# A change to a kernel

A Trainium2 kernel in Tile. Each change is traced through the code before it is run; then its result is given, and at the end why.

## The inputs

From the reference program:

~~~python
kernel_name = 'mk_xattn_seq_d2_seqx_r2_b4c051'
~~~

The reference program's inputs, by name, type and shape:

~~~text
x: float32 [4, 1024, 512]
ctx_1024: float32 [4, 64, 512]
L0_xattn_Wq_s: float32 [16, 512, 32]
L0_xattn_bq_s: float32 [16, 32]
L0_xattn_Wk_s: float32 [16, 512, 32]
L0_xattn_bk_s: float32 [16, 32]
L0_xattn_Wv_s: float32 [16, 512, 32]
L0_xattn_bv_s: float32 [16, 32]
L0_xattn_W1: float32 [512, 512]
L0_xattn_b1: float32 [512]
L0_xattn_g1: float32 [512]
L0_xattn_be1: float32 [512]
L0_xattn_Wq_c: float32 [16, 512, 32]
L0_xattn_bq_c: float32 [16, 32]
L0_xattn_Wk_c: float32 [16, 512, 32]
L0_xattn_bk_c: float32 [16, 32]
L0_xattn_Wv_c: float32 [16, 512, 32]
L0_xattn_bv_c: float32 [16, 32]
L0_xattn_W2: float32 [512, 512]
L0_xattn_b2: float32 [512]
L0_xattn_g2: float32 [512]
L0_xattn_be2: float32 [512]
L0_xattn_g3: float32 [512]
L0_xattn_be3: float32 [512]
L0_xattn_Wf1: float32 [512, 2048]
L0_xattn_bf1: float32 [2048]
L0_xattn_Wf2: float32 [2048, 512]
L0_xattn_bf2: float32 [512]
L1_xattn_Wt: float32 [512, 512]
L1_xattn_bt: float32 [512]
L1_xattn_Wv: float32 [512, 512]
L1_xattn_bv: float32 [512]
L1_xattn_Wg: float32 [512, 1024]
L1_xattn_bg: float32 [512]
L1_xattn_gamma: float32 [512]
L1_xattn_beta: float32 [512]
~~~

## The kernel

This version passes the check below. Parts that the changes do not touch are left out, as marked.

~~~python
import math
from contextlib import ExitStack
import concourse.bass as bass
import concourse.tile as tile
from concourse import mybir
from concourse._compat import with_exitstack
from concourse.masks import make_identity
F32 = mybir.dt.float32
FR = mybir.dt.float32r
AF = mybir.ActivationFunctionType
ALU = mybir.AluOpType
AX = mybir.AxisListType
PSUM = bass.MemoryType.PSUM
DRAM = bass.MemoryType.DRAM
P = 128
B, T, C, H = 4, 1024, 512, 16
DH = C // H
S = 64
FF = 4 * C
NC = C // P
NF = FF // P
TG = 512
NJ = TG // P
NG = T // TG
NT = T // P
HG = P // DH
EPS = 1e-5
QSCALE = math.sqrt(DH)
# ... lines 29 to 34 stand in the diff
ROWS = ["b1", "b2", "bv_c", "bf2", "gamma", "beta", "bg", "bv1"]
def raw(ap):
    return ap.bitcast(F32)
@with_exitstack
def decoder_then_fusion(ctx: ExitStack, tc: tile.TileContext, x, ctxT, cols, rows,
                        Wq_s, Wk_s, Wv_s, W1, Wq_c, Wk_c, Wv_c, W2, Wf1, Wf2,
                        Wt, WvT, WgT, out):
    nc = tc.nc
    const = ctx.enter_context(tc.tile_pool(name="const", reuse_waits="tile", bufs=1))
    small = ctx.enter_context(tc.tile_pool(name="small", reuse_waits="tile", bufs=8))
    dram = ctx.enter_context(tc.tile_pool(name="dram", bufs=1, space=DRAM))
    def chunks(w):
        return w.rearrange("(c p) n -> p c n", p=P)
    def load_row(pool, name, eng=None):
        i = ROWS.index(name)
        t = pool.tile([P, C], F32, tag=f"row_{name}", name=f"row_{name}")
        (eng or nc.scalar).dma_start(t, rows[i : i + 1, :].to_broadcast([P, C]))
        return t
    def split(hi, lo, src, uid, lo_eng=None):
        nc.scalar.copy(hi, src)
        (lo_eng or nc.vector).tensor_tensor(lo, src, hi, ALU.subtract)
    def split_biased(hi, lo, src, bias):
        nc.scalar.activation(hi, src, AF.Identity, bias=bias)
        nc.vector.scalar_tensor_tensor(lo, src, bias, hi, ALU.add, ALU.subtract)
    def load_split(pool, stage, w, name, sign=1.0, eng=None, tag="stage", width=C):
        k, n = w.shape[0] // P, w.shape[1]
        hi = pool.tile([P, k, n], FR, tag=f"{name}_hi", name=f"{name}_hi")
        lo = pool.tile([P, k, n], FR, tag=f"{name}_lo", name=f"{name}_lo")
        for c in range(k):
            for m in range(0, n, C):
                st = stage.tile([P, width], F32, tag=tag, name=f"st_{name}_{c}_{m}")[:, :C]
                (eng or nc.sync).dma_start(st, chunks(w)[:, c, m : m + C])
                at = slice(m, m + C)
                nc.scalar.activation(hi[:, c, at], st, AF.Copy, scale=sign)
                if sign == 1.0:
                    nc.vector.tensor_tensor(lo[:, c, at], st, hi[:, c, at], ALU.subtract)
                else:
                    nc.vector.scalar_tensor_tensor(lo[:, c, at], st, sign, hi[:, c, at],
                                                   ALU.mult, ALU.subtract)
        return hi, lo
    def products(ps, a, b, n_terms, a_at, b_at, extra=None):
        last = n_terms - 1
        for c in range(n_terms):
            for k, (i, j) in enumerate(((0, 0), (0, 1), (1, 0))):
                nc.tensor.matmul(ps, a_at(a[i], c), b_at(b[j], c), start=c == 0 and k == 0,
                                 stop=extra is None and c == last and k == 2)
        if extra is not None:
            nc.tensor.matmul(ps, extra[0], extra[1], start=False, stop=True)
    def product_steps(psum_of, a, b, a_at, b_at, width, end):
        held = {}
        def step(c):
            if c == 0:
                held["ps"] = psum_of()
            for k, (i, j) in enumerate(((0, 0), (0, 1), (1, 0))):
                nc.tensor.matmul(held["ps"], a_at(a()[i], c), b_at(b()[j], c),
# ... lines 90 to 96 stand in the diff
        streams = [s for s in streams if s]
        left = [sum(t for t, _ in s) or 1 for s in streams]
        total, at = list(left), [0] * len(streams)
        while any(i < len(s) for i, s in zip(at, streams)):
            k = min((k for k in range(len(streams)) if at[k] < len(streams[k])),
                    key=lambda k: (1 - left[k] / total[k]) / speed[k])
            t, f = streams[k][at[k]]
            if sooner[k]:
                with tc.high_priority(offset=sooner[k]):
                    f()
            else:
                f()
            left[k] -= t
            at[k] += 1
    ident = const.tile([P, P], F32, tag="ident", name="ident")
    make_identity(nc, ident)
    ident_r = const.tile([P, P], FR, tag="ident_r", name="ident_r")
# ... lines 114 to 119 left out
    for i, name in enumerate(("bq_s", "bq_c")):
        nc.vector.tensor_scalar(nbq[:, i * NC : (i + 1) * NC],
                                colv[:, COL_AT[name] : COL_AT[name] + NC], -1.0, None, ALU.mult)
    def col(name, c):
        at = COL_AT[name] + c
        return colv[:, at : at + 1]
    def moments(src, uid):
        stats = small.tile([P, nc.vector.BN_STATS_DIM], F32, tag="stats", name=f"stats_{uid}")
        nc.vector.bn_stats(stats, src)
# ... lines 129 to 134 left out
    def normalise(dst, src, uid):
        mean, rstd = moments(src, uid)
        nc.vector.tensor_scalar(dst, src, mean, rstd, ALU.subtract, ALU.mult)
    def normalised_T(parts, tiles, g, be, uid, new_psum):
        for c in range(NC):
            tp = new_psum(f"tpn_{uid}_{c}")
            for j, t in enumerate(tiles):
                nc.tensor.transpose(tp[:, j * P : (j + 1) * P], t[:, c * P : (c + 1) * P], ident)
            nc.scalar.activation(tp, tp, AF.Identity, bias=col(be, c), scale=col(g, c))
            split(parts[0][:, c, :], parts[1][:, c, :], tp, f"{uid}_{c}")
    groups = [(b, n) for b in range(B) for n in range(NG)]
    def dram_tiles(name, keys, shape):
        return {k: dram.tile(shape, F32, tag=f"{name}_{'_'.join(map(str, k))}",
                             name=f"{name}_{'_'.join(map(str, k))}") for k in keys}
    q_dram, k_dram = (dram_tiles(f"{w}d", [(b, n, g) for b, n in groups for g in range(NC)],
                                 [2 * DH, HG * TG]) for w in "qk")
    v_dram = dram_tiles("vd", [(b,) for b in range(B)], [P, NT, C])
    av_dram = dram_tiles("avd", [(b, n, g) for b, n in groups for g in range(NC)], [P, TG])
    den_dram = dram_tiles("dend", groups, [H, TG])
    inv_dram = dram_tiles("invd", groups, [H, TG])
    tiles_all = [(b, i) for b in range(B) for i in range(NT)]
# ... lines 156 to 158 left out
    side_dram = dram.tile([3, B, C], F32, tag="side_d", name="side_d")
    gate_bias_dram = dram.tile([1, C], F32, tag="gb_d", name="gb_d")
    agree0_dram = dram.tile([1, B], F32, tag="a0_d", name="a0_d")
    kc_dram = dram.tile([P, NC * B * S], F32, tag="kc_d", name="kc_d")
    vc_dram = dram.tile([B * S, C], F32, tag="vc_d", name="vc_d")
    def setup(psum, rows_pool, stage_pool):
# ... lines 165 to 170 left out
        def halve(pool, name, tag=None):
            parts = [pool.tile([P, NC, C], FR, tag=f"{tag or name}{k}", name=f"{name}{k}") for k in range(2)]
            for c in range(NC):
                split(parts[0][:, c], parts[1][:, c], held[name][:, c], f"{name}_{c}")
            held[name] = parts
        def halve_small(name, src):
            shape = [P, NC, src.shape[-1]]
            parts = [rows_pool.tile(shape, FR, tag=f"{name}{k}", name=f"{name}{k}") for k in range(2)]
            nc.vector.tensor_copy(parts[0], src)
            nc.vector.tensor_tensor(parts[1], src, parts[0], ALU.subtract)
            held[name] = parts
        def put(ps, m, bias, dst, uid):
# ... lines 183 to 187 left out
            nc.sync.dma_start(dst, out_row[:m])
        def across(a, m, w, bias, dst, uid):
            return product_steps(lambda: psum(f"psp_{uid}")[:m], lambda: held[a], lambda: held[w],
                                 lambda t, c: t[:, c, :], lambda t, c: t[:, c, :], C,
                                 lambda ps: put(ps, m, bias, dst, uid))
        def across_raw(a, m, w, bias, dst, uid):
            def step(c):
                if c == 0:
                    held["ps"] = psum(f"psp_{uid}")[:m]
                nc.tensor.matmul(held["ps"], held[a][:, c, :], held[w][:, c, :], start=c == 0, stop=c == NC - 1)
                if c == NC - 1:
                    put(held["ps"], m, bias, dst, uid)
            return [(4 * C, lambda c=c: step(c)) for c in range(NC)]
        def matrix(pool):
            def loads():
                load("wt", Wt)
                load("wgt", WgT[:C])
                row("bg")
                row("bv1")
                row("bv_c")
                bt = rows_pool.tile([P, NC, 1], F32, tag="bt", name="bt")
                nc.vector.tensor_copy(bt.rearrange("p c n -> p (c n)"), colv[:, COL_AT["bt"] : COL_AT["bt"] + NC])
                halve_small("bt", bt)
# ... lines 211 to 215 left out
            def merged(ps, o):
                parts = [rows_pool.tile([P, C], FR, tag=f"wm{k}", name=f"wm{k}_{o}") for k in range(2)]
                split(parts[0], parts[1], ps, f"wm_{o}")
                for k in range(2):
                    nc.sync.dma_start(wm_dram[:, k, o], raw(parts[k]))
            steps = [(0, loads), (0, split_loads)]
            for o in range(NC):
                steps += product_steps(lambda o=o: psum(f"pm_{o}"), lambda: held["wt"], lambda: held["wgt"],
                                       lambda w, c, o=o: w[:, c, o * P : (o + 1) * P],
                                       lambda w, c: w[:, c, :], C, lambda ps, o=o: merged(ps, o))
            return steps + across("bt", 1, "wgt", "bg", gate_bias_dram, "b")
        def context(pool):
            def load_context():
                held["kcT"] = pool.tile([P, NC, B * S], F32, tag="kcT", name="kcT_a")
                held["ct"] = [pool.tile([P, NC, B * S], FR, tag=f"ct{k}", name=f"ct{k}") for k in range(2)]
                held["pooled"] = rows_pool.tile([P, NC, B], F32, tag="pooled", name="pooled")
                for c in range(NC):
                    st = rows_pool.tile([P, C], F32, tag="side", name=f"st_ct_{c}", bufs=2)[:, : B * S]
                    nc.scalar.dma_start(st, ctxT[c * P : (c + 1) * P, :])
                    split(held["ct"][0][:, c], held["ct"][1][:, c], st, f"ct_{c}")
                    nc.vector.tensor_reduce(held["pooled"][:, c], st.rearrange("p (b s) -> p b s", s=S),
                                            AX.X, ALU.add)
                nc.vector.tensor_scalar(held["pooled"], held["pooled"], 1.0 / S, None, ALU.mult)
            def weight(name, w):
                parts = [pool.tile([P, NC, C], FR, tag=f"w{k}", name=f"{name}{k}") for k in range(2)]
                for c in range(NC):
                    st = rows_pool.tile([P, C], F32, tag="side", name=f"st_{name}_{c}", bufs=2)
                    nc.scalar.dma_start(st, chunks(w)[:, c])
                    split(parts[0][:, c], parts[1][:, c], st, f"{name}_{c}")
                held[name] = parts
            def keys(ps, g):
# ... lines 247 to 249 left out
            steps = [(0, load_context), (0, lambda: weight("wkc", Wk_c))]
            for g in range(NC):
                steps += product_steps(
                    lambda g=g: psum(f"pkc_{g}")[:, : B * S], lambda: held["wkc"], lambda: held["ct"],
                    lambda w, c, g=g: w[:, c, g * P : (g + 1) * P], lambda t, c: t[:, c, :], B * S,
                    lambda ps, g=g: keys(ps, g))
            steps.append((0, lambda: weight("wvc", Wv_c)))
            for i in range(B * S // P):
                steps += product_steps(
# ... lines 259 to 261 left out
            return steps
        def vision():
            def project():
                ps = psum("pvp")
                for o in range(NC):
                    for c in range(NC):
                        nc.tensor.matmul(ps[:, o * B : (o + 1) * B], held["wvT"][:, c, o * P : (o + 1) * P],
                                         held["pooled"][:, c, :], start=c == 0, stop=c == NC - 1)
                vpT = rows_pool.tile([P, NC, B], F32, tag="vpT", name="vpT")
                for o in range(NC):
                    nc.vector.tensor_scalar(vpT[:, o, :], ps[:, o * B : (o + 1) * B], col("bv1", o), None,
                                            ALU.add)
                held["vpT"] = vpT
            def constant():
                ps = psum("pag0")
                for c in range(NC):
                    nc.tensor.matmul(ps[:1, :B], col("bt", c), held["vpT"][:, c, :], start=c == 0,
                                     stop=c == NC - 1)
                agree0 = rows_pool.tile([1, B], F32, tag="agree0", name="agree0")
                nc.vector.tensor_copy(agree0, ps[:1, :B])
                nc.sync.dma_start(agree0_dram, agree0)
            steps = [(16, project)] + across_raw("pooled", B, "wvT", "bv1", side_dram[0], "v")
            steps.append((0, lambda: load("wt", Wt)))
            steps += across_raw("vpT", B, "wgv", None, side_dram[1], "g") + [(16, constant)]
            return steps + across_raw("vpT", B, "wt", None, side_dram[2], "a")
        return matrix, context, vision
    def self_attention(ph):
        QST, KST = 3, 4
        STACK_ORDER = ["qs2", "ks0", "ks1", "qs0", "qs1", "ks2", "ks3"]
        stacks = {}
        for w in STACK_ORDER:
            stk = ph.enter_context(tc.tile_pool(name=f"stk_{w}", reuse_waits="tile", bufs=1))
# ... lines 294 to 304 stand in the diff
        xp = fronts_of.enter_context(tc.tile_pool(name="xp_a", reuse_waits="tile", bufs=4))
# ... lines 306 to 312 stand in the diff
                                fill=MASKED, base=0, pattern=[[-1, P]], channel_multiplier=1)
        reach = cst.tile([P, P], F32, tag="reach", name="reach")
        nc.gpsimd.memset(reach, -FAR)
        nc.gpsimd.affine_select(out=reach, in_=reach, compare_op=ALU.is_ge, fill=FAR, base=0,
                                pattern=[[1, P]], channel_multiplier=-1)
        ones = cst.tile([P, DH], F32, tag="ones", name="ones")
        nc.gpsimd.memset(ones, 1.0)
        KS, KM = 3 * DH, 3 * DH + 2
        q_stacks = [stacks[f"qs{i}"] for i in range(QST)]
        k_stacks = [stacks[f"ks{i}"] for i in range(KST)]
# ... lines 323 to 330 stand in the diff
            hs = []
            def load(j):
                i = n * NJ + j
                t = xp.tile([P, C], F32, tag="x", name=f"x_{b}_{i}")
                nc.sync.dma_start(t, x[b, i * P : (i + 1) * P, :])
                normalise(t, t, f"{uid}_{j}")
                hs.append(t)
            def turn():
                parts = [xnp.tile([P, NC, TG], FR, tag=f"xn{n}_{k}", name=f"xn{k}_{uid}") for k in range(2)]
# ... lines 340 to 345 stand in the diff
            t = wp.tile([P, 2, NC, w], FR, tag=f"w{w}", name=f"w{which}_{i}", bufs=None if w == P else 1)
            if (which, i) in slices:
                nc.sync.dma_start(raw(t), slices[which, i])
                return t
            src, sign = sources[which]
            st = ptp.tile([P, 2, TG], F32, tag="pT", name=f"st_{which}_{i}")
            st = st.rearrange("p a b -> p (a b)")[:, : NC * w].rearrange("p (c n) -> p c n", c=NC)
            nc.sync.dma_start(st, chunks(src)[:, :, i * w : (i + 1) * w])
            nc.scalar.activation(t[:, 0], st, AF.Copy, scale=sign)
            nc.vector.scalar_tensor_tensor(t[:, 1], st, sign, t[:, 0], ALU.mult, ALU.subtract)
            slices[which, i] = dram.tile([P, 2, NC, w], F32, tag=f"w{which}{i}", name=f"w{which}{i}")
            nc.sync.dma_start(slices[which, i], raw(t))
            return t
        ws = {}
        def values(b, n, half):
            def load():
                if n == 0:
                    ws["v"] = weight_slice("v", half, C // 2)
            def end(ps, j):
                v = outp.tile([P, C // 2], F32, tag="vout", name=f"vout_{b}_{n}_{half}_{j}")
                nc.scalar.copy(v, ps)
                nc.sync.dma_start(v_dram[b,][:, n * NJ + j, half * (C // 2) : (half + 1) * (C // 2)], v)
            steps = [(0, load)]
            for j in range(NJ):
                steps += product_steps(
                    lambda j=j: psum(f"pv_{b}_{n}_{half}_{j}")[:, : C // 2],
                    lambda: xn[b, n], lambda: [ws["v"][:, 0], ws["v"][:, 1]],
                    lambda a, c, j=j: a[:, c, j * P : (j + 1) * P], lambda w, c: w[:, c, :], C // 2,
                    lambda ps, j=j: end(ps, j))
            return steps
        def project(b, n, g):
            steps = []
            for which, to in (("k", k_dram), ("q", q_dram)):
                def load(which=which):
                    if n == 0:
                        ws[which, g] = weight_slice(which, g, P)
                def end(ps, which=which, to=to):
                    parts = [qkp.tile([P, TG], FR, tag=f"part{k}", name=f"{which}{k}_{b}_{n}_{g}")
# ... lines 384 to 406 stand in the diff
                    slot = k_held.index(key)
                else:
                    slot = next(i for i in order if k_held[i] not in used)
                    k_held[slot] = key
                    stack, src = raw(k_stacks[slot]), k_dram[b, m, g]
                    flat = stack.rearrange("p r t -> p (r t)")
                    nc.sync.dma_start(flat[DH : 3 * DH], src)
                    nc.sync.dma_start(flat[:DH], src[:DH])
# ... lines 415 to 440 stand in the diff
                    nc.vector.tensor_reduce(dst, sc, AX.X, ALU.min)
# ... lines 442 to 459 stand in the diff
            for k in range(2):
# ... lines 461 to 482 stand in the diff
                    k = min(m, 2)
                    at = (r + i) % 2
# ... lines 485 to 563 stand in the diff
                pieces.append(matrix(late_pool("matrix")))
            elif u == first_late + 1:
                close_late()
                pieces.append(context(late_pool("context")))
# ... lines 568 to 578 stand in the diff
            close_late()
    def cross_attention(ph):
        def pool(name, bufs=1, **kw):
            return ph.enter_context(tc.tile_pool(name=f"{name}_x", bufs=bufs, reuse_waits="tile", **kw))
        w1p, rowp, hp, wqp, xnp, wts = pool("w1"), pool("row"), pool("hp", 4), pool("wq"), pool("xn"), pool("wts")
        sap, avp, xp = pool("sa", side="right"), pool("av", 2, side="right"), pool("xp", 12, side="right")
        ps_mm = ph.enter_context(tc.tile_pool(name="ps_mm_x", reuse_waits="tile", bufs=3, space=PSUM))
        ps_tp = ph.enter_context(tc.tile_pool(name="ps_tp_x", reuse_waits="tile", bufs=1, space=PSUM))
        ps_av = ph.enter_context(tc.tile_pool(name="ps_av_x", reuse_waits="tile", bufs=2, space=PSUM))
        ps_sc = ph.enter_context(tc.tile_pool(name="ps_sc_x", reuse_waits="tile", bufs=2, space=PSUM))
        def psum(name):
            return ps_mm.tile([P, TG], F32, tag="mm", name=name)
        w1 = load_split(w1p, xp, W1, "w1", tag="x")
        b1, b2 = load_row(rowp, "b1"), load_row(wts, "b2")
        big = ph.enter_context(tc.tile_pool(name="big_x", reuse_waits="tile", bufs=1))
        ptp = ph.enter_context(tc.tile_pool(name="pt_x", reuse_waits="tile", bufs=3))
        def parts_of(name, uid, bufs=1):
            pool = {"qT": big, "sa": sap, "xn": xnp}[name]
            return [pool.tile([P, NC, TG], FR, tag=f"{name}{k}", name=f"{name}{k}_{uid}", bufs=bufs)
                    for k in range(2)]
        sas, state = {}, {}
        def self_parts(b, n):
            uid = f"x{b}_{n}"
            flat = "h (a t) -> (h a) t"
            def invert():
                dens = small.tile([P, H * TG // P], F32, tag="dens", name=f"dens_{uid}", bufs=2)
                nc.sync.dma_start(dens, den_dram[b, n].rearrange(flat, t=H * TG // P))
                nc.vector.reciprocal(dens, dens)
                nc.sync.dma_start(inv_dram[b, n].rearrange(flat, t=H * TG // P), dens)
                sas[b, n] = parts_of("sa", uid)
            def divide(g):
                inv = avp.tile([P, TG], F32, tag="inv", name=f"inv_{uid}_{g}")
                src = inv_dram[b, n].rearrange("(g r) t -> g r t", r=HG)
                for r in range(HG):
                    nc.sync.dma_start(inv[r * DH : (r + 1) * DH],
                                      src[g, r : r + 1].to_broadcast([DH, TG]))
                av = avp.tile([P, TG], F32, tag="sav", name=f"sav_{uid}_{g}")
                nc.sync.dma_start(av, av_dram[b, n, g])
                nc.gpsimd.tensor_tensor(av, av, inv, ALU.mult)
                sa = sas[b, n]
                split_biased(sa[0][:, g, :], sa[1][:, g, :], av, col("bv_s", g))
            return [(0, invert)] + [(1, lambda g=g: divide(g)) for g in range(NC)]
        def self_end(b, n):
            uid = f"x{b}_{n}"
            xs, hs, held = [], [], {}
            def load(j):
# ... lines 625 to 628 left out
                xs.append(t)
            def added(ps, j):
# ... lines 631 to 635 left out
                hs.append(h)
            def turn(c):
# ... lines 638 to 641 left out
                tp = psum(f"tpn_{uid}_{c}")
                for j, t in enumerate(hs):
                    nc.tensor.transpose(tp[:, j * P : (j + 1) * P], t[:, c * P : (c + 1) * P], ident)
                nc.scalar.activation(tp, tp, AF.Identity, bias=col("be2", c), scale=col("g2", c))
                split(xn[0][:, c, :], xn[1][:, c, :], tp, f"{uid}_{c}")
# ... lines 647 to 649 left out
            loads = [(0, lambda j=j: load(j)) for j in range(NJ)]
# ... lines 651 to 663 left out
            return self_parts(b, n) + loads, adds, turns, queries
        def cross(b, n):
            xs, qT = state[b, n]
            keys = kbd[b % 2]
            HH = H // 2
            held = {}
            def spread_keys():
                for r in range(HG):
                    at = slice(r * DH, (r + 1) * DH)
                    block = [t[at, :, r * S : (r + 1) * S] for t in keys]
                    nc.vector.tensor_copy(block[0], kcT[at, :, b, :])
                    nc.vector.tensor_tensor(block[1], kcT[at, :, b, :], block[0], ALU.subtract)
            def scores(j, half):
                uid = f"c{b}_{n * NJ + j}_{half}"
                sc = ps_sc.tile([P, HH, S], F32, tag="sc", name=f"sc_{uid}")
                flat = sc.rearrange("p h s -> p (h s)")
                for k in range(2):
                    g = half * 2 + k
                    products(flat[:, k * HG * S : (k + 1) * HG * S], qT, keys, 1,
                             lambda t, c: t[:, g, j * P : (j + 1) * P], lambda t, c: t[:, g, :])
                top = small.tile([P, HH], F32, tag="topc", name=f"top_{uid}", bufs=2)
                nc.vector.tensor_reduce(top, sc, AX.X, ALU.min)
                pr = ptp.tile([P, HH, S], F32, tag="p", name=f"p_{uid}")
                den = small.tile([P, HH], F32, tag="denc", name=f"den_{uid}", bufs=2)
                if half:
                    nc.vector.tensor_scalar(top, top, QSCALE, None, ALU.mult)
                    for h in range(HH):
                        nc.scalar.activation(pr[:, h], sc[:, h], AF.Exp, scale=-QSCALE,
                                             bias=top[:, h : h + 1], accum_out=den[:, h : h + 1])
                else:
                    nc.vector.tensor_tensor(pr, sc, top.unsqueeze(2).to_broadcast([P, HH, S]), ALU.subtract)
                    nc.scalar.activation(pr, pr, AF.Exp, scale=-QSCALE)
                    nc.vector.tensor_reduce(den, pr, AX.X, ALU.add)
                inv = small.tile([P, HH], F32, tag="invc", name=f"inv_{uid}", bufs=2)
                nc.vector.reciprocal(inv, den)
                nc.gpsimd.tensor_tensor(pr, pr, inv.unsqueeze(2).to_broadcast([P, HH, S]), ALU.mult)
                held[j, half] = pr
            def turn(j, half):
                uid = f"c{b}_{n * NJ + j}_{half}"
                pr = held.pop((j, half)).rearrange("p h s -> p (h s)")
                tp = ps_tp.tile([P, TG], F32, tag="tp", name=f"tpp_{uid}")
# ... lines 705 to 709 left out
            def weigh(j, half):
                uid = f"c{b}_{n * NJ + j}_{half}"
                if half == 0:
                    held["av", j] = ps_av.tile([P, TG], F32, tag="av", name=f"av_{uid}")
                av, pT = held["av", j], held["pT", j, half]
# ... lines 715 to 719 left out
                if half:
                    ca = [ptp.tile([P, NC, P], FR, tag=f"ca{k}", name=f"ca{k}_{uid}", bufs=2)
                          for k in range(2)]
                    flat = [t.rearrange("p c q -> p (c q)") for t in ca]
# ... lines 724 to 730 left out
                return product_steps(lambda: ps_av.tile([P, C], F32, tag="av", name=f"po_c{b}_{n * NJ + j}"),
                                     lambda: held["ca", j], lambda: w2,
                                     lambda a, c: a[:, c, :], lambda w, c: w[:, c, :], C,
                                     lambda ps: added(ps, j))
            steps = [(0, spread_keys)] if n == 0 else []
# ... lines 736 to 753 left out
        for b in range(B):
            for k in range(2):
                src = vc_dram[b * S : (b + 1) * S, :].rearrange("s (n r d) -> s n r d", r=2, d=DH)
# ... lines 757 to 766 left out
        for k, at in enumerate(groups):
# ... lines 768 to 773 left out
    def feed_forward(ph):
        def pool(name, bufs=1, **kw):
            return ph.enter_context(tc.tile_pool(name=f"{name}_f", bufs=bufs, reuse_waits="tile", **kw))
# ... lines 777 to 792 left out
        def weight(which, f):
# ... lines 794 to 800 left out
            st = gz.tile([P, C], F32, tag="g", name=f"st_wf{which}_{f}")
            eng = nc.scalar if which == 1 else nc.sync
# ... lines 803 to 810 left out
            else:
                slices[which, f] = dram.tile([P, 2, C], F32, tag=f"wf{which}d{f}", name=f"wf{which}d{f}")
                nc.sync.dma_start(slices[which, f], raw(t))
            return t
        def front(b, n):
# ... lines 816 to 822 left out
            def turn(c):
# ... lines 824 to 827 left out
                tp = psum_tp(f"tpn_{uid}_{c}")
# ... lines 829 to 839 left out
        def spare(kept, name):
# ... lines 841 to 843 left out
        def feed(b, n, xn, turns):
# ... lines 845 to 855 left out
            def hidden(ps, f):
                h = t512.tile([P, TG], F32, tag="hT", name=f"hT_{uid}_{f}")
                nc.scalar.activation(h, ps, AF.Relu, bias=col("bf1", f))
                parts = [t512.tile([P, TG], FR, tag=f"hs{i}", name=f"hs{i}_{uid}_{f}") for i in range(2)]
# ... lines 860 to 862 left out
            def first(f):
# ... lines 864 to 870 left out
            def second(f):
                def step(j):
                    if f == 0:
                        acc.append(ps_acc.tile([P, C], F32, tag="acc", name=f"acc_{uid}_{j}"))
                    for m, (i0, i1) in enumerate(((0, 0), (0, 1), (1, 0))):
                        nc.tensor.matmul(acc[j], held[f][i0][:, j * P : (j + 1) * P], w[2, f][:, i1],
                                         start=f == 0 and m == 0, stop=f == NF - 1 and m == 2)
                    if f == NF - 1:
                        end(j)
# ... lines 880 to 889 left out
            steps = [(0, begin)]
# ... lines 891 to 898 left out
        def gates(b, n):
            steps = []
            for j in range(NJ):
                i, held = n * NJ + j, {}
                uid = f"o{b}_{i}"
                def turn(i=i, held=held, uid=uid):
                    tp = bank("mm" if i in kept_tiles(b) else "tp", f"tp_{uid}")
# ... lines 906 to 969 left out
        loads, turns, xn = front(*groups[0])
        run(loads + turns)
        loads, turns, xn_next = front(*groups[1])
# ... lines 973 to 1009 left out
_OUT = (B, T, C)
def kernel(**inputs):
# ... lines 1012 to 1034 left out
    args = [nc.dram_tensor(k, v.shape, mybir.dt.from_np(v.dtype), kind="ExternalInput").ap()
            for k, v in arrays.items()]
    args.append(nc.dram_tensor("out_0", _OUT, F32, kind="ExternalOutput").ap())
# ... lines 1038 to 1041 left out
~~~

## The check

Each version is built for the chip and then run in the instruction-level simulator with its race detector on. The run must end, and the outputs must be finite and agree with the reference within bounds. A version can fail by a data race, a semaphore race, a deadlock, NaN or inf, wrong values, a read of memory that it has not written, or a refusal by the build. The simulator fills memory that was never written with NaN and refuses most reads of bytes that still belong to an earlier tile. Tile gives a tile its slot at its first write; tiles of one tag take their slots in the order in which the code first writes them, while other ready work may be reordered; a deadlock over slots is found when the kernel is built. The race detector takes semaphore waits and drains, with what follows from them, as order. Queue order serves between TensorE's matmuls and transposes, except in the row-tile case below; on another engine it does not order a compute instruction's write after an earlier compute instruction's read, whatever the distance. It also counts as data races, when nothing orders them, two engines on one PSUM bank and 32-partition quadrant, reads included; two matmuls from different row tiles of one tiling mode into one bank and quadrant; and two Pool instructions in which different Q7 cores both read or both write the same 16 partitions, the cores being counted from each operand's start partition. A wait on an engine's compute instruction covers its earlier compute instructions. Most reads of SBUF or PSUM bytes last written under another tensor's name are refused, padding included.

## Change 1, to the kernel above

~~~diff
--- before.py
+++ after.py
@@ -29,6 +29,7 @@
 MASKED = 1e38
 FAR = 1e37
 TOP = 3e38
+Z = {'s': 4, 'f': 0, 'st': 3, 'av': 1, 'tpm': 's', 'den': 'st', 'main': 1.0, 'ahead0': 1.3, 'ahead1': 1.3, 'phi0': 10, 'phi1': 10, 'dv': [], 'tpl': 6, 'fill': 1.0, 'so0': 0, 'so1': 0, 'so2': 0, 'den_at': -2, 'o3': [0, 3, 1, 2], 'o9': [0, 7, 1, 6, 2, 5, 4, 3], 'o5': [0, 5, 1, 4, 2, 3], 'o7': [0, 2, 1, 3, 7, 4, 5, 6], 'val': {(0, 1): (1, 0), (1, 1): (0, 1), (2, 1): (1, 1)}, 'lat': [0.5, 0.8, 0.5, 0], 'pt': 4, 'per': 1, 'den_add': 'p', 'dve': 1}
 COLS = ["bq_s", "bk_s", "bv_s", "g1", "be1", "g2", "be2", "bq_c", "bk_c", "g3", "be3", "bt", "bv1", "bf1"]
 COL_AT = {name: NC * i for i, name in enumerate(COLS)}
 NCOLS = NC * (len(COLS) - 1) + NF
@@ -90,7 +91,11 @@
                                  start=c == 0 and k == 0, stop=c == NC - 1 and k == 2)
             if c == NC - 1:
                 end(held["ps"])
-        return [(3 * width, lambda c=c: step(c)) for c in range(NC)]
+        per = Z["per"]
+        def steps(c):
+            for i in range(c, c + per):
+                step(i)
+        return [(3 * width * per, lambda c=c: steps(c)) for c in range(0, NC, per)]
     def run(*streams, speed=None, sooner=None):
         speed = [v for v, s in zip(speed or [1.0] * len(streams), streams) if s]
         sooner = [v for v, s in zip(sooner or [0] * len(streams), streams) if s]
@@ -294,11 +299,13 @@
             stacks[w] = stk.tile([P, HG, TG], FR, tag=w, name=w)
         cst = ph.enter_context(tc.tile_pool(name="cst_a", reuse_waits="tile", bufs=1))
         outp = ph.enter_context(tc.tile_pool(name="out_a", reuse_waits="tile", bufs=2))
-        vp = ph.enter_context(tc.tile_pool(name="v_a", reuse_waits="tile", bufs=3))
-        ptp = ph.enter_context(tc.tile_pool(name="pt_a", reuse_waits="tile", bufs=4))
-        ps_s = ph.enter_context(tc.tile_pool(name="ps_s", reuse_waits="tile", bufs=4, space=PSUM))
-        ps_st = ph.enter_context(tc.tile_pool(name="ps_st", reuse_waits="tile", bufs=3, space=PSUM))
-        ps_av = ph.enter_context(tc.tile_pool(name="ps_av", reuse_waits="tile", bufs=1, space=PSUM))
+        vp = ph.enter_context(tc.tile_pool(name="v_a", reuse_waits="tile", bufs=2))
+        ptp = ph.enter_context(tc.tile_pool(name="pt_a", reuse_waits="tile", bufs=Z["pt"]))
+        ps_s = ph.enter_context(tc.tile_pool(name="ps_s", reuse_waits="tile", bufs=Z["s"], space=PSUM))
+        ps_st = ph.enter_context(tc.tile_pool(name="ps_st", reuse_waits="tile", bufs=Z["st"], space=PSUM)) if Z["st"] else None
+        ps_av = ph.enter_context(tc.tile_pool(name="ps_av", reuse_waits="tile", bufs=Z["av"], space=PSUM))
+        ps_f = ph.enter_context(tc.tile_pool(name="ps_f", reuse_waits="tile", bufs=Z["f"], space=PSUM)) if Z["f"] else None
+        ps_of = {"s": (ps_s, "s"), "st": (ps_st, "st") if ps_st else (ps_s, "s"), "f": (ps_f, "f"), "av": (ps_av, "av")}
         fronts_of = ExitStack()
         ph.push(fronts_of)
         wp = fronts_of.enter_context(tc.tile_pool(name="w_a", reuse_waits="tile", bufs=4))
@@ -306,7 +313,7 @@
         xnp = fronts_of.enter_context(tc.tile_pool(name="xn_a", reuse_waits="tile", bufs=1))
         qkp = fronts_of.enter_context(tc.tile_pool(name="qk_a", reuse_waits="tile", bufs=2))
         def psum(name):
-            return ps_s.tile([P, TG], F32, tag="s", name=name)
+            return (ps_f or ps_s).tile([P, TG], F32, tag="f" if ps_f else "s", name=name)
         mask = cst.tile([P, TG], F32, tag="mask", name="mask")
         nc.gpsimd.memset(mask, 0.0)
         nc.gpsimd.affine_select(out=mask[:, TG - P :], in_=mask[:, TG - P :], compare_op=ALU.is_ge,
@@ -323,8 +330,8 @@
         def ones_rows():
             for t in k_stacks:
                 nc.gpsimd.memset(raw(t[KS:KM]), 1.0)
-        AHEAD = 3
-        LATENCY = [0.8, 1.2, 0.0]
+        AHEAD = 4
+        LATENCY = Z["lat"]
         xn = {}
         def front(b, n):
             uid = f"s{b}_{n}"
@@ -340,6 +347,14 @@
                 normalised_T(parts, hs, "g1", "be1", uid, psum)
                 xn[b, n] = parts
             return [(0, lambda j=j: load(j)) for j in range(NJ)], [(4 * TG, turn)]
+        def tiles_of(b, g):
+            return [(0, 1, 2, 3), (4, 5, 6, 7)] if (b, g) == (0, 0) else [(0, 1, 6, 7), (2, 3, 4, 5)]
+        def columns(tiles, n):
+            at = [j for j, tile in enumerate(tiles) if tile // NJ == n]
+            if not at:
+                return None
+            first = tiles[at[0]] % NJ
+            return slice(at[0] * P, (at[-1] + 1) * P), slice(first * P, (first + len(at)) * P)
         sources = {"k": (Wk_s, 1.0), "q": (Wq_s, -1.0), "v": (Wv_s, 1.0)}
         slices = {}
         def weight_slice(which, i, w):
@@ -384,23 +399,27 @@
                              for k in range(2)]
                     bias = col("bk_s", g) if which == "k" else nbq[:, g : g + 1]
                     split_biased(parts[0], parts[1], ps, bias)
-                    for k in range(2):
-                        dst = to[b, n, g][k * DH : (k + 1) * DH].rearrange("d (r t) -> r d t", t=TG)
-                        nc.sync.dma_start(dst, raw(parts[k]))
+                    moves = [(to[b, n, g], slice(0, TG), slice(0, TG))] if which == "k" else [
+                        (to[b, h, g], *shared) for h, tiles in enumerate(tiles_of(b, g))
+                        if (shared := columns(tiles, n))]
+                    for dram_tile, at, src in moves:
+                        for k in range(2):
+                            dst = dram_tile[k * DH : (k + 1) * DH].rearrange("d (r t) -> r d t", t=TG)
+                            nc.sync.dma_start(dst[:, :, at], raw(parts[k])[:, src])
                 steps.append((0, load))
                 steps += product_steps(
                     lambda which=which: psum(f"p{which}_{b}_{n}_{g}"),
                     lambda which=which: [ws[which, g][:, 0], ws[which, g][:, 1]], lambda: xn[b, n],
                     lambda a, c: a[:, c, :], lambda a, c: a[:, c, :], TG, end)
             return steps
-        units = [(b, g, n) for b in range(B) for g in range(NC) for n in range(NG)]
+        units = [(b, g, h, tiles) for b in range(B) for g in range(NC) for h, tiles in enumerate(tiles_of(b, g))]
         order = list(range(KST))
-        k_at, k_held, q_at, v_at = {}, [None] * KST, {}, {}
+        k_at, k_held, q_at, v_at, v_held = {}, [None] * KST, {}, {}, set()
         def keys_of(u):
-            b, g, n = units[u]
-            return [(b, g, m) for m in range(n + 1)]
+            b, g, _, tiles = units[u]
+            return [(b, g, m) for m in range(tiles[-1] // NJ + 1)]
         def load_stacks(u, since):
-            b, g, n = units[u]
+            b, g, h, _ = units[u]
             used = {k for w in range(since, u + 1) for k in keys_of(w)}
             for m, key in enumerate(keys_of(u)):
                 if key in k_held:
@@ -415,26 +434,32 @@
                 order.remove(slot)
                 order.append(slot)
                 k_at[u, m] = k_stacks[slot]
-            v_at[u] = vp.tile([P, NT, P], F32, tag="v", name=f"v_{u}")
-            keys = (n + 1) * NJ
-            nc.sync.dma_start(v_at[u][:, :keys], v_dram[b,][:, :keys, g * P : (g + 1) * P])
+            if (b, g) not in v_at:
+                v_at[b, g] = vp.tile([P, NT, P], F32, tag="v", name=f"v_{b}_{g}")
+            new = [key[2] for key in keys_of(u) if key not in v_held]
+            v_held.update(keys_of(u))
+            if new:
+                kbs = slice(new[0] * NJ, (new[-1] + 1) * NJ)
+                nc.sync.dma_start(v_at[b, g][:, kbs], v_dram[b,][:, kbs, g * P : (g + 1) * P])
             q_at[u] = q_stacks[u % len(q_stacks)]
             flat = raw(q_at[u]).rearrange("p r t -> p (r t)")
-            nc.sync.dma_start(flat[: 2 * DH], q_dram[b, n, g])
-            nc.sync.dma_start(flat[2 * DH : 3 * DH], q_dram[b, n, g][:DH])
+            nc.sync.dma_start(flat[: 2 * DH], q_dram[b, h, g])
+            nc.sync.dma_start(flat[2 * DH : 3 * DH], q_dram[b, h, g][:DH])
         def maxima(u):
-            b, g, n = units[u]
+            tiles = units[u][3]
             held = {}
             def begin():
                 held["top"] = small.tile([P, NG, HG * NJ], F32, tag="top", name=f"top_{u}", bufs=2)
+            def width(tile, m):
+                return min(TG, (tile + 1) * P - m * TG)
             def scores(r, j, m):
-                w = (j + 1) * P if m == n else TG
+                w = width(tiles[j], m)
                 sc = ps_s.tile([P, TG], F32, tag="s", name=f"s_{u}_{r}_{j}_{m}")
                 nc.tensor.matmul(sc[:, :w], q_at[u][:KS, r, j * P : (j + 1) * P],
                                  k_at[u, m][:KS, r, :w], start=True, stop=True)
                 at = r * NJ + j
                 dst = held["top"][:, m, at : at + 1]
-                if m == n:
+                if m == tiles[j] // NJ:
                     nc.vector.tensor_tensor_reduce(sc[:, :w], sc[:, :w], mask[:, TG - w :],
                                                    1.0, TOP, ALU.add, ALU.min, dst)
                 else:
@@ -442,18 +467,20 @@
             steps = [(0, begin)]
             for r in range(HG):
                 for j in range(NJ):
-                    steps += [((j + 1) * P if m == n else TG, lambda r=r, j=j, m=m: scores(r, j, m))
-                              for m in range(n + 1)]
+                    steps += [(width(tiles[j], m), lambda r=r, j=j, m=m: scores(r, j, m))
+                              for m in range(tiles[j] // NJ + 1)]
             return steps + [(0, lambda: put_maxima(u, held["top"]))]
         def put_maxima(u, top):
-            n, qs = units[u][2], q_at[u]
+            tiles, qs = units[u][3], q_at[u]
             least = top[:, 0]
-            if n:
-                nc.vector.tensor_tensor(least, least, top[:, 1], ALU.min)
+            far = [j for j, tile in enumerate(tiles) if tile >= NJ]
+            if far:
+                a, c = (t.rearrange("p (r j) -> p r j", j=NJ)[:, :, far[0] :] for t in (least, top[:, 1]))
+                nc.vector.tensor_tensor(a, a, c, ALU.min)
             parts = small.tile([P, 2, HG * NJ], FR, tag="mp", name=f"mp_{u}", bufs=2)
             nc.vector.tensor_scalar(parts[:, 0], least, -1.0, None, ALU.mult)
             nc.vector.scalar_tensor_tensor(parts[:, 1], least, -1.0, parts[:, 0], ALU.mult, ALU.subtract)
-            tp = ps_s.tile([2 * HG * NJ, P], FR, tag="s", name=f"tpm_{u}")
+            tp = ps_of[Z["tpm"]][0].tile([2 * HG * NJ, P], FR, tag=ps_of[Z["tpm"]][1], name=f"tpm_{u}")
             nc.tensor.transpose(tp, parts.rearrange("p k m -> p (k m)"), ident_r)
             mT = small.tile([2 * HG * NJ, P], FR, tag="mT", name=f"mT_{u}", bufs=2)
             nc.vector.tensor_copy(mT, tp)
@@ -461,22 +488,23 @@
                 nc.sync.dma_start(raw(qs[KS + k : KS + k + 1].rearrange("p r (j q) -> p (r j) q", q=P)),
                                   raw(mT[k * HG * NJ : (k + 1) * HG * NJ, :]))
         def attend(u):
-            b, g, n = units[u]
-            order = [0,7,1,6,2,5,4,3] if n else [0,3,1,2]
+            b, g, h, tiles = units[u]
+            order = Z["o%d" % tiles[-1]] if tiles[0] != 4 else Z["o9"]
+            first_col = [P * sum(tile < kb for tile in tiles) for kb in range(tiles[-1] + 1)]
             last = order[-1]
             held = {}
             def exps(kb, r, m):
-                c0 = max(0, (kb - n * NJ) * P)
+                c0 = first_col[kb]
                 w = TG - c0
                 if r == 0:
                     tag, bufs = ("total", 4) if kb == order[0] else ("pT", None)
                     held[kb] = [ptp.tile([P, 2, TG], F32, tag=tag, name=f"pT_{u}_{kb}_{i}", bufs=bufs)
                                 for i in range(2)]
-                st = ps_st.tile([P, m, w], F32, tag="st", name=f"st_{u}_{kb}_{r}")
+                st = ps_of["st"][0].tile([P, m, w], F32, tag=ps_of["st"][1], name=f"st_{u}_{kb}_{r}")
                 for i in range(m):
                     nc.tensor.matmul(st[:, i], k_at[u, kb // NJ][:KM, r + i, (kb % NJ) * P : (kb % NJ + 1) * P],
                                      q_at[u][:KM, r + i, c0:], start=True, stop=True)
-                if kb >= n * NJ:
+                if kb in tiles:
                     nc.vector.tensor_tensor(st[:, :, :P], st[:, :, :P],
                                             reach.unsqueeze(1).to_broadcast([P, m, P]), ALU.max)
                 for i in range(0, m, 2):
@@ -485,79 +513,91 @@
                     nc.scalar.activation(held[kb][(r + i) // 2][:, at : at + k, c0:], st[:, i : i + k], AF.Exp,
                                          scale=-QSCALE)
             def weigh(kb):
-                c0 = max(0, (kb - n * NJ) * P)
+                c0 = first_col[kb]
                 if kb == order[0]:
                     held["av"] = ps_av.tile([P, TG], F32, tag="av", name=f"av_{u}")
                 for r in range(HG):
                     nc.tensor.matmul(held["av"][r * DH : (r + 1) * DH, c0:],
-                                     v_at[u][:, kb, r * DH : (r + 1) * DH],
+                                     v_at[b, g][:, kb, r * DH : (r + 1) * DH],
                                      held[kb][r // 2][:, r % 2, c0:], start=kb == order[0], stop=kb == last)
                 if kb != order[0]:
-                    spare = u + AHEAD - len(units)
+                    spare = u + 3 - len(units)
                     for i, (t, p) in enumerate(zip(held[0], held[kb])):
-                        eng = nc.vector if i and spare >= 0 and (kb % 2 or spare > 1) else nc.gpsimd
+                        eng = nc.vector if i and (spare >= 0 and (kb % 2 or spare > 1) or spare < 0 and kb in Z["dv"]) else nc.gpsimd
                         eng.tensor_tensor(t[:, :, c0:], t[:, :, c0:], p[:, :, c0:], ALU.add)
                 if kb == last:
                     avs = outp.tile([P, TG], F32, tag="avs", name=f"avs_{u}", bufs=1)
                     nc.scalar.copy(avs, held["av"])
-                    nc.sync.dma_start(av_dram[b, n, g], avs)
+                    for n in range(NG):
+                        if shared := columns(tiles, n):
+                            nc.sync.dma_start(av_dram[b, n, g][:, shared[1]], avs[:, shared[0]])
             def sums():
-                den = ps_st.tile([P, TG], F32, tag="st", name=f"den_{u}")
+                den = ps_of[Z["den"]][0].tile([P, TG], F32, tag=ps_of[Z["den"]][1], name=f"den_{u}")
                 for r in range(HG):
                     nc.tensor.matmul(den[r * DH : (r + 1) * DH, :], ones, held[0][r // 2][:, r % 2, :],
                                      start=True, stop=True)
                 dens = outp.tile([P, TG], F32, tag="dens", name=f"dens_{u}", bufs=1)
                 nc.scalar.copy(dens, den)
-                nc.sync.dma_start(den_dram[b, n][g * HG : (g + 1) * HG, :], dens[::DH, :])
+                for n in range(NG):
+                    if shared := columns(tiles, n):
+                        nc.sync.dma_start(den_dram[b, n][g * HG : (g + 1) * HG, shared[1]], dens[::DH, shared[0]])
             steps = []
             for i, kb in enumerate(order + [None]):
                 if kb is not None:
-                    w = TG - max(0, (kb - n * NJ) * P)
+                    w = TG - first_col[kb]
                     m = TG // w if w <= TG // 2 else 1
                     steps += [(m * w, lambda kb=kb, r=r, m=m: exps(kb, r, m)) for r in range(0, HG, m)]
                 if i:
                     kb = order[i - 1]
-                    w = TG - max(0, (kb - n * NJ) * P)
+                    w = TG - first_col[kb]
                     steps.append((4 * w, lambda kb=kb: weigh(kb)))
             return steps, [(5 * TG, sums)]
         pieces = []
         fronts = {at: front(*at) for at in groups}
-        for b, g, n in units:
+        for b, g, n in [(b, g, n) for b in range(B) for g in range(NC) for n in range(NG)]:
             piece = project(b, n, g)
-            if (g, n) == (0, 0) and b == 0:
-                piece = fronts[b, 0][0] + [(0, ones_rows)] + fronts[b, 0][1] + fronts[b, 1][0] + piece
             if (g, n) == (0, 0):
-                piece = fronts[b, 1][1] + piece if b else piece + fronts[b, 1][1] + values(b, 0, 0)
-            if (g, n) == (0, 1):
-                piece = piece + values(b, 1, 0)
-            elif (g, n) == (1, 1):
-                piece = piece + values(b, 0, 1)
-            elif (g, n) == (2, 1):
-                piece = piece + values(b, 1, 1)
+                piece = (fronts[b, 1][1] + piece if b else
+                         fronts[b, 0][0] + [(0, ones_rows)] + fronts[b, 0][1] + fronts[b, 1][0] + piece
+                         + fronts[b, 1][1] + values(b, 0, 0))
+            elif (g, n) in Z["val"]:
+                piece = piece + values(b, *Z["val"][g, n])
             if b + 1 < B:
                 if (g, n) == (2, 1):
                     piece = piece + fronts[b + 1, 0][0]
+                elif (g, n) == (3, 0):
+                    piece = piece + fronts[b + 1, 0][1]
                 elif (g, n) == (3, 1):
-                    piece = fronts[b + 1, 0][1] + piece + values(b + 1, 0, 0) + fronts[b + 1, 1][0]
+                    piece = piece + values(b + 1, 0, 0) + fronts[b + 1, 1][0]
             pieces.append(piece)
         def loads(u, since):
             return [(0, lambda: load_stacks(u, since))]
         run(pieces[0])
         load_stacks(0, 0)
         run(maxima(0), pieces[1] + loads(1, 0))
-        pieces[AHEAD] = pieces[2] + loads(2, 0) + pieces[AHEAD]
+        pieces[AHEAD] = pieces[2] + pieces[3] + loads(2, 0) + pieces[AHEAD]
         late = []
         def late_pool(name):
             late.append(tc.tile_pool(name=name, bufs=1, reuse_waits="tile"))
             return late[-1].__enter__()
         def close_late():
             late.pop().__exit__(None, None, None)
+        begun = []
         before, first_late = [], len(units) - AHEAD
         for u in range(len(units)):
             if u and u + 2 < len(units):
                 load_stacks(u + 2, u)
             main, after = attend(u)
-            ahead = maxima(u + 1) if u + 1 < len(units) else []
+            n = u % 2
+            ahead, begun = begun, []
+            if not ahead and u + 1 < len(units):
+                ahead = maxima(u + 1)
+            if u and u + 2 < len(units) and Z["phi%d" % n]:
+                begun = maxima(u + 2)
+                k = Z["phi%d" % n]
+                first = begun[: k]
+                first.insert(Z["tpl"], ahead.pop())
+                ahead, begun = ahead + first, begun[k:]
             if u == first_late:
                 fronts_of.close()
                 matrix, context, vision = setup(psum, late_pool("rows_a"), late_pool("stage_a"))
@@ -568,11 +608,11 @@
             elif u == first_late + 2:
                 close_late()
                 pieces.append(vision())
-            fill = pieces[u + AHEAD]
-            if u >= first_late:
+            fill = pieces[u + AHEAD] if u + AHEAD < len(pieces) else []
+            if u >= first_late and fill:
                 lead = next(i for i, (t, _) in enumerate(fill) if t)
                 fill.insert(lead, (LATENCY[u - first_late] * sum(t for t, _ in fill), lambda: None))
-            run(main[: 3 * HG + 2] + before + main[3 * HG + 2 :], ahead, fill, speed=(1.0, 1.2 if u else 2, 1.0), sooner=(20, 20, 0))
+            run(main[: 3 * HG + Z["den_at"]] + before + main[3 * HG + Z["den_at"] :], ahead, fill, speed=(Z["main"], Z["ahead%d" % n] if u else 2, Z["fill"]), sooner=(Z["so0"], Z["so1"], Z["so2"]))
             before = after
         run(before)
         while late:
~~~

### Trace

1. Hunks in order.
 - `Z`: a constant table.
 - `product_steps`: steps grouped by `per` = 1.
 - Pools: `vp` 3 to 2 slots, PSUM 4+3+1 banks, `ps_f` None, `ps_of` added.
 - `psum`: falls to `ps_s`, tag "s". `AHEAD` 3 to 4, `LATENCY` four entries.
 - `tiles_of`, `columns`: regroup query tiles. `project.end` scatters q columns into `q_dram[b, h, g]`.
 - `units`, `keys_of`, `load_stacks`: v tile per (b, g), loaded by key group.
 - `maxima`, `put_maxima`: width per tile, partial minimum.
 - `attend`: `first_col`, new orders, v lookup, split stores of av and den.
 - Pieces: `fronts[b + 1, 0][1]` moved.
 - Main loop: ten steps of `maxima(u + 2)` start during u, sums move to `main[:10]`, priorities become 0.

2. Helpers. `steps(c)` with `per` 1 calls `step(c)` for c = 0..3 with the old weight. `(ps_f or ps_s)` gives `ps_s`. PSUM takes 8 banks, as before. `ps_of[Z["den"]]` is `ps_st`/"st" and `ps_of[Z["tpm"]]` is `ps_s`/"s". No change of bank results.

3. q layout. For (0,1,6,7): n=0 gives at [0,1], unit columns 0:256 from source 0:256; n=1 gives at [2,3], 256:512 from source 256:512. For (2,3,4,5): n=0 sends source 256:512 to 0:256; n=1 sends source 0:256 to 256:512. For (0,0) each unit comes wholly from one n, and `columns` returns None for the other. Every column of each `q_dram[b, h, g]` is written once. The walrus stands in the condition, evaluated before `*shared`. Each DMA is [4,32,256] against [128,256], the same form with a shorter last run.

4. Is any q, k or v read before it is written? Piece p = 8b+2g+n, the same numbering as units. `load_stacks(u+2, u)` is emitted after the fills up to piece u+3.
 - Even u+2 needs pieces u+2 and u+3: emitted. Odd u+2 needs u+1 and u+2: emitted.
 - Start: unit 0 needs piece 0 only (tiles 0..3, keys m=0). Unit 1 follows `pieces[1]`. Unit 2 follows `pieces[2] + pieces[3]` in the changed `pieces[AHEAD]`.
 - Values: half 0 is written in pieces 8b-1 (or 0) and 8b+1, half 1 in 8b+3 and 8b+5. Unit 8b+4 is loaded at u=8b+2, after piece 8b+5. Unit 8b+8 is loaded at u=8b+6, after piece 8b+9.
 Each lands exactly on time, and the DRAM tile dependencies carry the waits.

5. v tile. Unit 0: `new` = [0], blocks 0:4; unit 1: `new` = [1], blocks 4:8, same tile. Unit 2: `new` = [0,1], blocks 0:8; unit 3: nothing. Are two slots enough? v(0,2) is first written by `load_stacks(4, 2)` at u=2; v(0,0) was last read by `weigh` of unit 1, already emitted. At odd u no new tile arises. Two suffice.

6. Stacks. k: `since`..u+2 spans two (b, g) pairs, at most 4 keys for `KST` = 4, so `next(...)` always finds a slot and resident keys stay. q: `(u+2) % 3` equals `(u-1) % 3`, whose readers in `attend(u-1)` precede. `maxima(u+2)` reads stacks loaded at the top of u, and `q_at[u+2]` exists there.

7. Early maxima. At u=1 `begun` is empty, so `ahead = maxima(2)`; `maxima(3)` begins. It has 1+24+1 = 26 steps; ten move, and `ahead.pop()` is `put_maxima(2)`, inserted at index 6, after all scores of unit 2. At u=2 `ahead` holds the 16 left with their `put_maxima`. At u=30 `ahead` is the remainder, at u=31 empty. `put_maxima(u)` thus always precedes `attend(u)`. Tag "top" has 2 slots: u+1 and u+2 live together, and u was released in the run of u-1. It fits.

8. Is `top` read where unwritten? m=0 is scored for every tile, so `top[:, 0]` is full. `far` is [2,3], [0..3] or empty; the minimum touches only j from `far[0]`, where m=1 was scored. Widths: tile 6 gives 512 and 384, tile 4 gives 512 and 128, tile 2 gives 384. The mask applies at `m == tiles[j] // NJ`, where the last 128 of w are the diagonal block. Correct.

9. `attend`. (0,1,6,7): `first_col` = 0,128,256,256,256,256,256,384. `kb in tiles` masks the first 128 columns, which hold tile kb; kb 2..5 are unmasked for tiles 6 and 7. (2,3,4,5): 0,0,0,128,256,384, order `o5` with six blocks. (4,5,6,7) takes `o9`, (0,1,2,3) `o3`. All orders start at 0, so `held[0]` is the total, full width, with `start`. Width 384 gives m=1; 256 gives 2; 128 gives 4; at most one bank. `exps`, `weigh` and the adds use the same c0, so no unwritten pT column is read.

10. Stores. `av_dram` and `den_dram` columns `shared[1]` come from `shared[0]`: outside (0,0), for n=0, tiles 0,1 from h=0 and 2,3 from h=1; likewise n=1; for (0,0) each n comes wholly from one unit. Both DRAM tiles are complete. Loop variable `n` in `weigh` and `sums` is local; the outer `n = u % 2` is captured by none of the printed helpers, which take n as a parameter.

11. Slot deadlock. pT has 4 slots: two blocks in flight plus a `weight_slice` stage tile could make five. The fifth waits for `weigh(kb)` and its adds, emitted later, but these need that block's exps, the "total" tiles, the av bank and v, none behind the stage tile. Other ready work may pass, so no cycle. Tag "total": two for u-1 until `sums`, two for u, 4 slots. `den` on "st" needs only adds of u-1. Tag "s" holds one open accumulator beside transient scores; nothing is held across.

12. Fronts. `fronts[b+1, 0][1]` now follows the project steps of (3,0), the last reader of xn[b,0]; `values(b,0,1)` ran in (1,1). The x tiles (4) are released by that turn before `fronts[b+1,1][0]` at (3,1). The `ws["v"]` sequence stays n=0 then n=1 per half.

13. Tail. `first_late` = 28; piece 31 was filled at u=27, so `fronts_of.close()` is safe. Matrix, context and vision become pieces 32..34 at u=28..30; u=31 takes `[]`, guarded by `and fill`. SBUF shrinks by 4 KiB per partition.

14. Weighing: no fault found. The riskiest access is `load_stacks(u+2, u)` reading a q tile fed by two projections; `pieces[AHEAD] = pieces[2] + pieces[3] + loads(2, 0) + ...` and `AHEAD = 4` close it. Left over is an unforeseen slot cycle from the new interleaving. A pass is expected.

Verdict before the run: it passes the check (chance of passing: 86 in 100).

### Result

The version passed the check.

## Why change 1 passed

A near version produced NaN or inf:

~~~text
NonfiniteError: kc_d_261 has 131072 nan elements, 100%
~~~

From that version to this one:

~~~diff
--- before.py
+++ after.py
@@ -609,7 +609,5 @@
                 close_late()
                 pieces.append(vision())
-            else:
-                pieces.append([])
-            fill = pieces[u + AHEAD]
+            fill = pieces[u + AHEAD] if u + AHEAD < len(pieces) else []
             if u >= first_late and fill:
                 lead = next(i for i, (t, _) in enumerate(fill) if t)
~~~

The near version broke in the list of fill work for the last units. The projections make 32 pieces, and with `AHEAD = 4` `first_late` is 28. In this version nothing is appended before u=28, so matrix, context and vision take indices 32, 33 and 34, which `pieces[u + AHEAD]` reads at u=28, 29 and 30. At u=31 index 35 does not exist, and `fill = pieces[u + AHEAD] if u + AHEAD < len(pieces) else []` supplies the empty list.

The near version instead had `else: pieces.append([])`, which also fires for u=0 to 27. By u=28 the list holds 60 entries, so the three late pieces land at 60, 61 and 62 while the fills read 32 to 35, all empty. `if u >= first_late and fill` skips them quietly, and the setup steps never run. The message fits: `kc_d` is `[P, NC * B * S]`, 128 × 1024 = 131072 elements, and 100% are NaN, the simulator's filling for memory never written. The store into `kc_dram` is not printed, but the keys it holds are made only by the steps of `context`. The deciding rule is the code's own list indexing. That q, k and v also arrive on time follows from `pieces[2] + pieces[3] + loads(2, 0)` and from fills reaching piece u+3 before `load_stacks(u + 2, u)`.

On a chip. No chip run of this version is shown, and a pass in the simulator leaves that open.

The trace in hindsight. The forecast was right. Step 13 decided the tail: pieces 32 to 34 are taken at u=28 to 30, and u=31 takes the guarded empty list. Its count agrees with the code. The trace's closing named the q load as the riskiest access, and step 4 closes that with counts that recompute. One detail of step 3 is too broad: "Each DMA is [4,32,256]" does not hold for (0,0), whose q moves stay 512 columns wide, as the k moves do; nothing rests on it. The pass settles, for the simulator and build, the doubt left in step 14 about a slot cycle from the new interleaving, which step 11 had argued only in outline.

To carry over. When a change alters how far ahead a list of work is indexed, count every append against every read over the whole loop, and check that the late entries land at the indices that are read, since an empty entry is skipped without an error.
